# A change to a kernel

A Trainium2 kernel in raw Bass. Each change is traced through the code before it is run; then its result is given, and at the end why.

## The inputs

From the reference program:

~~~python
kernel_name = 'mk_seq_postln_d1_jaxref_r8_7f47a7'
~~~

The reference program's inputs, by name, type and shape:

~~~text
L0_attn_x_BSE: float32 [4, 1024, 128]
L0_attn_w_q: float32 [128, 16, 64]
L0_attn_w_k: float32 [128, 16, 64]
L0_attn_w_v: float32 [128, 16, 64]
L0_attn_w_o: float32 [128, 16, 64]
L0_ffn_W_exp: float32 [128, 512]
L0_ffn_b_exp: float32 [512]
L0_ffn_up_weights: float32 [9, 256, 2, 2]
L0_ffn_up_bias: float32 [512]
L0_ffn_down_weights: float32 [9, 256, 2, 2]
L0_ffn_W_con: float32 [512, 128]
L0_ffn_b_con: float32 [128]
L0_ffn_down_bias: float32 [128]
~~~

## The kernel

This version passes the check below. Parts that the changes do not touch are left out, as marked.

~~~python
from contextlib import ExitStack
import concourse.bass as bass
from concourse import mybir
from concourse.alu_op_type import AluOpType as ALU
ACT = mybir.ActivationFunctionType
F32 = mybir.dt.float32
F32R = mybir.dt.float32r
AX_X = mybir.AxisListType.X
P = 128
B, S, D = 4, 1024, 128
H, K = 16, 64
PAIRS = H // 2
UNITS = B * PAIRS
TILES = S // P
CH = 512
CHUNKS = S // CH
TPC = CH // P
HID = 512
HT = HID // P
STAGES = 9
BLOCK_STAGES = 7
DOWN_LAG = 4
EPS = 1e-5
LOWEST = -3.0e38
STEPS = [(qc, kt) for qc in range(CHUNKS) for kt in range(TPC * (qc + 1))]
NS = len(STEPS)
START = [max(0, kt * P - qc * CH) for qc, kt in STEPS]
DIAG = [kt >= TPC * qc for qc, kt in STEPS]
ND = sum(DIAG)
SUMS = [(2 if START[s] else 1) if STEPS[s][1] == 1 else int(STEPS[s][1] > 1) for s in range(NS)]
NA = sum(SUMS)
PRING = 9
LAST_OF = [max(s for s in range(NS) if STEPS[s][0] == qc) for qc in range(CHUNKS)]
FIRST_OF = [min(s for s in range(NS) if STEPS[s][0] == qc) for qc in range(CHUNKS)]
def diags_until(s):
    return sum(DIAG[:s])
def adds_until(s):
    return sum(SUMS[:s]) if s >= 0 else -sum(SUMS[s:])
def adds_reading(s):
    return adds_until(s + 2 if STEPS[s][1] == 0 else s + 1)
PV_AFTER = {1: [-5, -4, -3, -2, -1], 8: [0, 1, 2, 3], 9: [4, 5, 6]}
PV_LEFT = [s + NS for ss in PV_AFTER.values() for s in ss if s < 0]
assert sorted(s % NS for ss in PV_AFTER.values() for s in ss) == list(range(NS))
MAXES = [("max", ((h, 0, 0), (h, 1, 0))) for h in range(2)]
MAXES += [("max", ((h, qt, 0),)) for qt in range(2, TPC) for h in range(2)]
CHUNK0_MAXES = len(MAXES)
MAXES += [("max", ((0, TPC, 1), (1, TPC, 1)))]
MAXES += [("max", ((h, qt, part),)) for qt in range(TPC, TILES) for part in range(2) for h in range(2)
          if (qt, part) != (TPC, 1)]
BETWEEN, BEHIND, LATE = range(3)
FILL = [[[], [], []] for _ in range(NS)]
# ... lines 52 to 62 left out
COMPOSE_AFTER = [4, 5, 9]
RECIP_AFTER = 2
SCALE_AFTER = 6
OUT_AT = ((11, 1), (11, 2))
FILLERS = [(s, place, f) for s in range(NS) for place in range(3) for f in FILL[s][place]]
EARLY = ("proj", 0, 0)
LAST_PROJ = ("proj", 1, 1)
assert sum(f[0] == "max" for _, _, f in FILLERS) == len(MAXES)
STAGE_UNIT = [1 + 5 * n // 3 for n in range(2 * STAGES + 1)]
COMPOSE = {}
# ... lines 73 to 77 left out
NWORK, BLK = 4, 32
LAY_UNITS = TILES // 2
LAY_AT = (8, 2)
ONCE_AT = {("wo", 0): (1, 3, 2), ("wo", 1): (1, 6, 2), ("bias", 0): (0, 9, 2), ("con", 0): (0, 10, 2)}
EARLY_GROUPS = 2 * (B - 1)
LAST_NORM_AT = (1, 1)
LAST_RECIP, LAST_SCALE = 1, 3
FFN_PIECES = [(g * TPC, (g + 1) * TPC) for g in range(B * CHUNKS - 1)]
FFN_PIECES += [(B * TILES - TPC, B * TILES - 2), (B * TILES - 2, B * TILES)]
ACT_RESULTS = 3
X1_AT = {("x1", g): (UNITS - 1, g + 2 + 4 * (g > 2), 2) for g in range(EARLY_GROUPS)} | {("w2", 0): (UNITS - 1, 11, 2)}
NORMALISE_AT = {t: ((t // TILES + 1) * PAIRS + 3 + t % TILES, 10) for t in range((B - 2) * TILES)}
NORMALISE_AT |= {t: ((B - 1) * PAIRS + 3 + t % TILES // 2, 9 + t % 2) for t in range((B - 2) * TILES, (B - 1) * TILES)}
DEVIATION_AT = {(b + 1) * PAIRS + 2: b for b in range(B - 1)}
OUT_BACK = {0: 1, 1: 2}
# ... lines 93 to 114 left out
PREFETCH = [("proj", 0, 0), ("v", 0), ("proj", 1, 0), ("proj", 0, 1), ("v", 1), ("proj", 1, 1)] + MAXES + [("proj", 0, 0)]
SCHEDULE, NUMBER, n = [], {}, len(PREFETCH)
for u in range(UNITS):
    SCHEDULE.append([])
    for s, place, f in unit_fillers(u):
        SCHEDULE[u].append((s, place, f, n))
        NUMBER[u, f] = n
        n += 1
NUMBER |= {(-1 - (i == len(PREFETCH) - 1) * 0, f): i for i, f in enumerate(PREFETCH[:-1])}
NUMBER |= {(-2, EARLY): 0, (-1, EARLY): len(PREFETCH) - 1}
LAST_NORM, LAST_OUT = n, n + 1
def fillers_at(u, s, place):
    return [(f, n) for at, p, f, n in SCHEDULE[u] if (at, p) == (s, place)]
NSC = 2
assert 2 * NS % NSC == 0 and LAST_PROJ in PREFETCH
def butterfly_op(eng, y, sides, w, stage, rows, part):
# ... lines 131 to 133 left out
    terms = [w[:, :, :, :, i] if rows else w[:, :, :, i, :] for i in range(2)]
    if sides is None:
        sides = terms
    else:
# ... lines 138 to 140 left out
    src = pairs[:, :, :, part:part + 1].broadcast_to([y.shape[0], width // 2 // s, s, 2])
    return eng.tensor_tensor(sides[part], src, terms[part], ALU.mult)
def post_norm_layer(nc, x, w_q, w_k, w_v, w_o, W_exp, b_exp, up_w, up_b, down_w, W_con, b_con, down_b, out):
    ctx = ExitStack()
    with ctx:
        def sb(name, shape, dt=F32):
            return ctx.enter_context(nc.sbuf_tensor(name, shape, dt))
        def sem(name):
            return ctx.enter_context(nc.semaphore(name))
        X = sb("X", [P, B * TILES, D])
        XTH = sb("XTH", [P, 2 * S], F32R)
        XTL = sb("XTL", [P, 2 * S], F32R)
        WQKV = sb("WQKV", [P, 3, H * K])
        WOT = sb("WOT", [P, PAIRS, D])
        OT = sb("OT", [P, 3, CHUNKS, CH])
        QH = sb("QH", [P, 2, 2, S], F32R)
        QL = sb("QL", [P, 2, 2, S], F32R)
        KHL = sb("KHL", [P, 2, 2, S], F32R)
        KH1 = sb("KH1", [P, 2, 2, S], F32R)
        PR = sb("PR", [P, PRING, 2, CH])
        SUM = sb("SUM", [P, 3, 2, CH])
        VLO = sb("VLO", [P, 4, TPC, 2 * K])
        VHI = sb("VHI", [P, 2, TPC, 2 * K])
        WST = sb("WST", [P, 2, 2, P], F32R)
        WSV = sb("WSV", [P, 2, 2 * P], F32R)
        CMASK = sb("CMASK", [P, CH])
        IDN = sb("IDN", [P, P])
        ONES = sb("ONES", [P, K])
        R0 = sb("R0", [P, CH])
        R = sb("R", [P, CHUNKS, CH])
        RCOL = sb("RCOL", [P, 2, 4 * CH // P])
        RROW = nc.dram_tensor("RROW", [2, CHUNKS * CH], F32, kind="Internal").ap()
        MP = sb("MP", [P, 2 * TILES, 2])
        NEGM = sb("NEGM", [P, BLK])
        NROW = sb("NROW", [BLK, P])
        MV = sb("MV", [P, B * TILES, 2])
        BS = sb("BS", [P, TPC, 6])
        RSTD = sb("RSTD", [P, B * TILES])
        HALF = sb("HALF", [P, B * TILES])
        SHIFT = sb("SHIFT", [P, B * TILES])
        W1 = sb("W1", [P, HID])
        SW = sb("SW", [P, 2 * HID])
        W2 = sb("W2", [P, HT, D])
        BC = sb("BC", [P, D])
        BIAS1 = sb("BIAS1", [P, HT])
        ot_flat = OT[:, :, :, :].rearrange("p a q c -> p (a q c)")
        inner_w = [ot_flat[0:HT, st * 2 * P:(st + 1) * 2 * P] for st in range(BLOCK_STAGES)]
        BLOCKS = R[0:HT, 0, 0:P]
        w_raw = PR[:, :, :, :].rearrange("p a h c -> p (a h c)")
        wo_nat = ot_flat[:, BLOCK_STAGES * 2 * P:BLOCK_STAGES * 2 * P + PAIRS * P]
        wcon_nat = R[:, 1, :].rearrange("p (t d) -> p t d", t=HT)
        fly = SUM[:, :, :, :].rearrange("p a h c -> p (a h c)")
        block_scratch, row_scratch = fly[0:HT, 0:2 * P], fly[0:1, 0:2 * HID]
        outer_w = [fly[0:1, (1 + i) * 2 * CH:(2 + i) * 2 * CH] for i in range(STAGES - BLOCK_STAGES)]
        down_row = SW[:, 0:D]
        BROW = R0[0:1, :]
        w2t = W2[:, :, :].rearrange("p t d -> p (t d)")
        up_b_row = w2t[0:1, :]
        x1_hi_slots = [T[:, 0, h, c * CH:(c + 1) * CH] for T in (QH, QL) for h in range(2) for c in range(CHUNKS)]
        x1_lo_slots = [T[:, 0, h, c * CH:(c + 1) * CH] for T in (KHL, KH1) for h in range(2) for c in range(CHUNKS)]
        W1H = WST[:, :, :, :].rearrange("p a n c -> p (a n c)")
        W1L = WSV[:, :, :].rearrange("p a c -> p (a c)")
        wqkv_flat = WQKV[:, :, :].rearrange("p n c -> p (n c)")
        G = [rows[:, i * HT * CH:(i + 1) * HT * CH].rearrange("p (t c) -> p t c", t=HT)
             for rows, i in [(w_raw, i) for i in range(DOWN_LAG)] + [(wqkv_flat, 0)]]
        SC = [ctx.enter_context(nc.psum_tensor(f"SC{i}", [P, CH], F32)) for i in range(NSC)]
        O = [ctx.enter_context(nc.psum_tensor(f"O{i}", [P, CH], F32)) for i in range(2)]
        WORK = [ctx.enter_context(nc.psum_tensor(f"WORK{i}", [P, CH], F32)) for i in range(NWORK)]
# ... lines 209 to 211 left out
        in_rows, blocks_done, brow_in = sem("in_rows"), sem("blocks_done"), sem("brow_in")
        stage_in, composed = sem("stage_in"), sem("composed")
        consts_set = sem("consts_set")
        rows_set, ones_rows_set, bc_made = sem("rows_set"), sem("ones_rows_set"), sem("bc_made")
        idn_set = sem("idn_set")
        pool_passed, dve_passed = sem("pool_passed"), sem("dve_passed")
        pool_self, dve_self = sem("pool_self"), sem("dve_self")
        laid_made, laid_copied, xt_hi = sem("laid_made"), sem("laid_copied"), sem("xt_hi")
        half_set, eps_added = sem("half_set"), sem("eps_added")
        brow_made, rstd_made, w2_made, w2_copied = sem("brow_made"), sem("rstd_made"), sem("w2_made"), sem("w2_copied")
        weights_hi, weights_lo = sem("weights_hi"), sem("weights_lo")
        v_weights_hi, v_weights_lo = sem("v_weights_hi"), sem("v_weights_lo")
        work_ready = sem("work_ready")
        work_free = [sem(f"work_free{i}") for i in range(NWORK)]
        qk_hi = sem("qk_hi")
        dup_landed = [sem("dup_landed0"), sem("dup_landed1")]
        sums_out, sums_landed, recip_made = sem("sums_out"), sem("sums_landed"), sem("recip_made")
        recip_landed, inverse_landed = sem("recip_landed"), sem("inverse_landed")
        negm_made, nrow_made, m_landed = sem("negm_made"), sem("nrow_made"), sem("m_landed")
        scores_ready, exp_done, mask_done = sem("scores_ready"), sem("exp_done"), sem("mask_done")
        pv_done, add_done, o_free = sem("pv_done"), sem("add_done"), sem("o_free")
        h1_added, stats_made = sem("h1_added"), sem("stats_made")
        x1_made, x1t_made, x1t_copied = sem("x1_made"), sem("x1t_made"), sem("x1t_copied")
        x1t_hi, w1_hi, w1_lo = sem("x1t_hi"), sem("w1_hi"), sem("w1_lo")
        hid_ready, gelu_done, y_ready, h2_made = sem("hid_ready"), sem("gelu_done"), sem("y_ready"), sem("h2_made")
        out_made, act_out_made, out_stored = sem("out_made"), sem("act_out_made"), sem("out_stored")
        shift_mult, shift_made = sem("shift_mult"), sem("shift_made")
        EXP_CREDIT, PV_CREDIT, ADD_CREDIT, O_CREDIT = NSC, PRING, PRING + 2, 2
        lay_banks = [SC[0][:, :], SC[1][:, :]]
        hid_banks = [SC[0][:, :], SC[1][:, :], WORK[(LAST_NORM - 1) % NWORK][:, :],
                     WORK[LAST_NORM % NWORK][:, :]]
        y_banks = [WORK[LAST_OUT % NWORK], WORK[(LAST_OUT + 1) % NWORK]]
        x_tiles = x.rearrange("b (t p) d -> p (b t) d", p=P)
        out_tiles = out.rearrange("b (t p) d -> p (b t) d", p=P)
        def y_bank(tile):
            return O[0] if tile >= FFN_PIECES[-1][0] else y_banks[tile // TPC % 2]
        def tokens_of(u):
            return u // PAIRS % 2 * S
        def v_units(u):
            return (u + 1, 4, 0) if u % 2 else (u, 2, TPC)
        def values(u, kt):
            return VLO[:, u % 4, kt, :] if kt < TPC else VHI[:, u % 2, kt - TPC, :]
        def keys_of(part, qt):
            lo = part * CH
            return lo, min(CH, (qt + 1) * P - lo)
        def ones_sums(unit, qc):
            return SUM[:, (unit * CHUNKS + qc) % 3, :, :]
        def attended(pair, qc):
            return OT[:, pair % 3, qc, :]
        def prob(unit, s, n=None):
            qc, kt = STEPS[s]
            n = CH - START[s] if n is None else n
            return PR[:, (unit * NS + s) % PRING, :, 0:n]
        block = ctx.enter_context(nc.Block())
        @block.sync
        def _(sp):
            sp.dma_start(X[:, 0:TPC, :], x_tiles[:, 0:TPC, :]).then_inc(in_x[0], 16)
            weights = [w.rearrange("e h k -> e (h k)") for w in (w_q, w_k, w_v)]
            first = [P, P, 2 * P]
            for n, w in enumerate(weights):
                sp.dma_start(WQKV[:, n, 0:first[n]], w[:, 0:first[n]]).then_inc(in_first, 16)
            sp.dma_start(X[:, TPC:TILES, :], x_tiles[:, TPC:TILES, :]).then_inc(in_x[1], 16)
            sp.dma_start(BLOCKS, b_exp.rearrange("(a n) -> a n", a=HT)).then_inc(in_b, 16)
            sp.dma_start(up_b_row, up_b.rearrange("(a n) -> a n", a=1)).then_inc(in_b, 16)
            def stage_weights(n):
                if n > 0:
                    sp.wait_ge(composed, 3 * n)
                else:
                    sp.wait_ge(bc_made, 1)
                w, st = (up_w, n) if n < STAGES else (down_w, 2 * STAGES - 1 - n)
                src = w[st:st + 1].rearrange("a k i o -> a (k i o)").broadcast_to([P, 2 * HID])
                sp.dma_start(SW[:, :], src).then_inc(stage_in, 16)
            for st in range(STAGES):
# ... lines 285 to 287 left out
                else:
                    sp.dma_start(outer_w[st - BLOCK_STAGES], w).then_inc(in_rows, 16)
            for n, w in enumerate(weights):
                sp.dma_start(WQKV[:, n, first[n]:], w[:, first[n]:]).then_inc(in_w, 16)
            def copies(unit):
                par = unit % 2
# ... lines 294 to 304 left out
            def rows(unit):
                par = unit % 2
                sp.wait_ge(nrow_made, (unit + 1))
                dst = QL[K:K + 1, par, :, :].rearrange("a h (t c) -> a (h t) c", t=TILES)
                sp.dma_start(dst.bitcast(F32), NROW[0:2 * TILES, :].bitcast(F32)).then_inc(m_landed, 16)
            def inverses(unit):
                sp.wait_ge(sums_out, unit + 1)
                sp.dma_start(RCOL[:, 0, :], R0[0:P:P // 4, :].rearrange("a (p e) -> a p e", p=P // 4)).then_inc(sums_landed, 16)
                sp.wait_ge(recip_made, unit + 1)
                sp.wait_ge(o_free, unit * CHUNKS + O_CREDIT)
                sp.dma_start(RROW.rearrange("h (p e) -> (h p) e", p=K), RCOL[:, 1, :]).then_inc(recip_landed, 16)
                sp.wait_ge(recip_landed, unit * 16 + 16)
                for h in range(2):
                    sp.dma_start(R[h * K:(h + 1) * K, :, :].rearrange("p q c -> p (q c)"),
                                 RROW[h:h + 1, :].broadcast_to([K, CHUNKS * CH])).then_inc(inverse_landed, 16)
# ... lines 320 to 325 left out
            sp.wait_ge(blocks_done, 1)
            sp.dma_start(BROW, BLOCKS).then_inc(brow_in, 16)
            sp.dma_start(W1[:, :], W_exp).then_inc(in_exp, 16)
            sp.dma_start(X[:, TILES:2 * TILES, :], x_tiles[:, TILES:2 * TILES, :]).then_inc(in_x[2], 16)
            rows(0)
            for u in range(UNITS):
                if u + 1 < UNITS:
                    copies(u + 1)
                if u < 2:
                    sp.dma_start(X[:, (u + 2) * TILES:(u + 3) * TILES, :],
                                 x_tiles[:, (u + 2) * TILES:(u + 3) * TILES, :]).then_inc(in_x[u + 3], 16)
                if u > 0:
                    inverses(u - 1)
                if u + 1 < UNITS:
                    rows(u + 1)
                for n in range(2 * STAGES):
                    if STAGE_UNIT[n] - 1 == u:
                        stage_weights(n)
            inverses(UNITS - 1)
            sp.wait_ge(m_landed, 16 * UNITS)
            for c in range(CHUNKS):
                sp.wait_ge(dup_landed[c], 64 * UNITS)
            for n, (first, end) in enumerate(FFN_PIECES):
                if n < ACT_RESULTS:
                    sp.wait_ge(out_made, end)
                else:
                    sp.wait_ge(act_out_made, end - FFN_PIECES[ACT_RESULTS][0])
                sp.dma_start(out_tiles[:, first:end, :], X[:, first:end, :]).then_inc(out_stored, 16)
            sp.wait_ge(out_stored, 16 * len(FFN_PIECES))
        @block.gpsimd
        def _(pool):
            nc.gpsimd.memset(IDN[:], 0.0).then_inc(pool_self, 1)
            nc.gpsimd.memset(CMASK[:], 0.0).then_inc(pool_self, 1)
            pool.wait_ge(pool_self, 1)
            nc.gpsimd.affine_select(out=IDN[:], in_=IDN[:], compare_op=ALU.not_equal, fill=1.0, base=0,
                                    pattern=[[-1, P]], channel_multiplier=1).then_inc(idn_set, 1)
            pool.wait_ge(pool_self, 2)
            nc.gpsimd.affine_select(out=CMASK[:, CH - P:], in_=CMASK[:, CH - P:], compare_op=ALU.is_ge, fill=LOWEST,
                                    base=0, pattern=[[-1, P]], channel_multiplier=1).then_inc(consts_set, 1)
            nc.gpsimd.memset(ONES[:], 1.0).then_inc(consts_set, 1)
            nc.gpsimd.memset(HALF[:], -0.5).then_inc(half_set, 1)
            pool.wait_ge(half_set, 1)
            nc.gpsimd.memset(KH1[K:P, :, :, :].bitcast(F32), 1.0).then_inc(ones_rows_set, 1)
            pool.wait_ge(ones_rows_set, 1)
            pool.sem_inc(add_done, ADD_CREDIT)
            pool_n = 2
            pool.wait_ge(in_b, 32)
            pool.wait_ge(in_rows, 16 * STAGES)
            for st in range(STAGES):
                y, scratch, w = (BLOCKS, block_scratch, inner_w[st]) if st < BLOCK_STAGES else \
                    (BROW, row_scratch, outer_w[st - BLOCK_STAGES])
                if st == BLOCK_STAGES:
                    pool.sem_inc(blocks_done, 1)
                    pool.wait_ge(brow_in, 16)
                for part in range(3):
                    butterfly_op(nc.gpsimd, y, scratch, w, st, True, part).then_inc(pool_self, 1)
                    pool_n += 1
                    if part > 0:
                        pool.wait_ge(pool_self, pool_n)
            nc.gpsimd.tensor_tensor(BROW[:, :], BROW[:, :], up_b_row, ALU.add).then_inc(brow_made, 1)
            fill = nc.gpsimd.to_reg(0.0)
            def mask(unit, s):
                if not DIAG[s]:
                    return
                pool.wait_ge(exp_done, (unit * (2 * NS) + (2 * s + 2 + EXP_CREDIT)))
                pool.sem_inc(pool_passed, 1)
                tri = prob(unit, s, P)
                nc.gpsimd.affine_select(out=tri, in_=tri, compare_op=ALU.is_ge, fill=fill, base=0,
                                        pattern=[[0, 2], [1, P]], channel_multiplier=-1).then_inc(mask_done, 1)
            def add(unit, s):
                qc, kt = STEPS[s]
                if kt == 0:
                    return
                if DIAG[s]:
                    pool.wait_ge(mask_done, (unit * (ND) + diags_until(s + 1)))
                else:
                    pool.wait_ge(exp_done, (unit * (2 * NS) + (2 * s + 2 + EXP_CREDIT)))
                total = ones_sums(unit, qc)[:, :, START[s]:]
                if kt > 1:
                    pool.wait_ge(add_done, (unit * (NA) + (adds_until(s) + ADD_CREDIT)))
                    nc.gpsimd.tensor_tensor(total, total, prob(unit, s), ALU.add).then_inc(add_done, 1)
                    return
                if unit + qc > 1:
                    pool.wait_ge(sums_out, unit - 1 + qc)
                first = prob(unit, FIRST_OF[qc])
                if START[s]:
                    pool.sem_inc(pool_passed, 1)
                    nc.gpsimd.tensor_copy(ones_sums(unit, qc)[:, :, 0:START[s]], first[:, :, 0:START[s]]).then_inc(add_done, 1)
                nc.gpsimd.tensor_tensor(total, first[:, :, START[s]:], prob(unit, s), ALU.add).then_inc(add_done, 1)
            def compose(n):
                st, part = n // 3, n % 3
                if n == 0:
                    pool.wait_ge(in_exp, 16)
                if n == 3 * STAGES:
                    pool.wait_ge(con_copied, 1)
                if part == 0:
                    pool.wait_ge(stage_in, 16 * (st + 1))
                if n > 0 and part != 1:
                    pool.wait_ge(composed, n)
                y, stage = (W1[:, :], st) if st < STAGES else (w2t, 2 * STAGES - 1 - st)
                butterfly_op(nc.gpsimd, y, None, SW[:, :], stage, st < STAGES, part).then_inc(composed, 1)
            deviations = [0]
            def deviation(lo, hi):
                rs = RSTD[:, lo:hi]
                nc.gpsimd.tensor_scalar(rs, MV[:, lo:hi, 1], EPS, None, ALU.add).then_inc(eps_added, 1)
                deviations[0] += 1
                pool.wait_ge(eps_added, deviations[0])
                nc.gpsimd.tensor_tensor(rs, rs, HALF[:, 0:hi - lo], ALU.pow).then_inc(rstd_made, 1)
            for u in range(UNITS):
                if u in DEVIATION_AT:
                    b = DEVIATION_AT[u]
                    pool.wait_ge(stats_made, (b + 1) * TILES)
                    deviation(b * TILES, (b + 1) * TILES)
                for s in range(NS):
                    mask(u, s)
                    if s > 0:
                        add(u, s - 1)
                    for n in COMPOSE.get((u, s), []):
                        compose(n)
                add(u, NS - 1)
            pool.wait_ge(stats_made, B * TILES)
            deviation((B - 1) * TILES, B * TILES)
            for n, (first, end) in enumerate(FFN_PIECES):
                pool.wait_ge(x1_made, min(end, B * TILES))
                pool.wait_ge(stats_made, B * TILES + end)
                deviation(first, end)
                if n >= ACT_RESULTS:
                    pool.wait_ge(rstd_made, B + n + 1)
                    nc.gpsimd.tensor_tensor(SHIFT[:, first:end], MV[:, first:end, 0], RSTD[:, first:end],
                                            ALU.mult).then_inc(shift_mult, 1)
                    pool.wait_ge(shift_mult, n - ACT_RESULTS + 1)
                    nc.gpsimd.tensor_scalar(SHIFT[:, first:end], SHIFT[:, first:end], -1.0, None,
                                            ALU.mult).then_inc(shift_made, 1)
        @block.tensor
        def _(pe):
            def lay(n):
                pe.wait_ge(in_x[n], 16)
                for i in range(TPC):
                    t = nc.tensor.transpose(lay_banks[n][:, i * P:(i + 1) * P], X[:, n * TPC + i, :], IDN[:])
                t.then_inc(laid_made, 1)
            pe.wait_ge(idn_set, 1)
            for n in range(CHUNKS):
                lay(n)
            def take_work(at):
                if at >= NWORK:
                    pe.wait_ge(work_free[at % NWORK], at // NWORK)
                return WORK[at % NWORK]
            def evacuated(at):
                pe.wait_ge(work_free[at % NWORK], (at // NWORK + 1))
            def filler(u, f, at):
                w = take_work(at)
                if f[0] == "proj":
                    _, n, c = f
                    unit = u + 1 + (f == EARLY)
                    if f == EARLY:
                        pe.wait_ge(weights_lo, unit + 1)
                    cols = slice(tokens_of(unit) + c * CH, tokens_of(unit) + (c + 1) * CH)
                    nc.tensor.matmul(w[:, :], WST[:, 0, n, :], XTH[:, cols], start=True, stop=False)
                    nc.tensor.matmul(w[:, :], WST[:, 1, n, :], XTH[:, cols], start=False, stop=False)
# ... lines 485 to 509 left out
                elif f[0] == "lay":
                    pe.wait_ge(in_x[f[1] + 1], 16)
                    for i in range(2):
                        t = nc.tensor.transpose(w[:, i * P:(i + 1) * P], X[:, f[1] * TILES + 2 * f[2] + i, :], IDN[:])
                elif f[0] == "out":
                    _, qc, last = f
# ... lines 516 to 529 left out
                elif f[0] == "con":
                    pe.wait_ge(in_con, 16)
                    for i in range(HT):
                        t = nc.tensor.transpose(w[:, i * P:(i + 1) * P], wcon_nat[:, i, :], IDN[:])
                elif f[0] == "bias":
                    pe.wait_ge(brow_made, 1)
                    for i in range(HT):
# ... lines 537 to 545 left out
            def norm(w, unit):
                pe.wait_ge(add_done, (unit + 1) * NA + ADD_CREDIT)
                M = P // 4
                for h in range(2):
                    for qc in range(CHUNKS):
                        at_row = (h * CHUNKS + qc) * M
                        t = nc.tensor.matmul(w[at_row:at_row + M, :], ONES[:, 0:M], ones_sums(unit, qc)[:, h, :],
                                             start=True, stop=True)
                t.then_inc(work_ready, 1)
# ... lines 555 to 570 left out
            def fill(u, s, place):
                for f, n in fillers_at(u, s, place):
                    filler(u, f, n)
# ... lines 574 to 587 left out
            def window(u):
                for s in range(NS):
                    scores(u, s)
                    fill(u, s, BEHIND)
                    for ps in PV_AFTER.get(s, []):
                        if ps >= 0:
                            pv(u, ps)
                        elif u > 0:
                            pv(u - 1, NS + ps)
                    fill(u, s, LATE)
            pe.wait_ge(consts_set, 2)
            pe.wait_ge(ones_rows_set, 1)
            for n, f in enumerate(PREFETCH):
                for c in range(CHUNKS):
                    if f in (("proj", 0, c), ("v", c)):
# ... lines 603 to 608 left out
            def transpose_x1(g):
                for i in range(TPC):
                    pe.wait_ge(x1_made, g * TPC + i + 1)
                    t = nc.tensor.transpose(O[g % 2][:, i * P:(i + 1) * P], X[:, g * TPC + i, :], IDN[:])
                t.then_inc(x1t_made, 1)
# ... lines 614 to 626 left out
            def down(g):
# ... lines 628 to 633 left out
                for i in range(TPC):
                    for t_ in range(HT):
                        t = nc.tensor.matmul(y_bank(g * TPC + i)[:, i * P:(i + 1) * P], G[g % (DOWN_LAG + 1)][:, t_, i * P:(i + 1) * P],
                                             W2[:, t_, :], start=t_ == 0, stop=t_ == HT - 1)
                    if any(end == g * TPC + i + 1 for _, end in FFN_PIECES):
                        t.then_inc(y_ready, 1)
            pe.wait_ge(exp_done, UNITS * 2 * NS + EXP_CREDIT)
# ... lines 641 to 655 left out
        def _(act):
            def hi(dst, src):
                return nc.scalar.activation(dst, src, ACT.Copy)
            def stage_weights(unit):
                col = unit % PAIRS * P
                hi(WST[:, 0, :, :], WQKV[:, 0:2, col:col + P]).then_inc(weights_hi, 1)
            def stage_v_weights(unit):
                col = unit % PAIRS * P
                hi(WSV[:, 0, :], WQKV[:, 2, col:col + 2 * P]).then_inc(v_weights_hi, 1)
            nc.scalar.preload_act_table_set("natural_log_exp_and_others")
            def lay(n):
                act.wait_ge(laid_made, n + 1)
                hi(XTH[:, n * CH:(n + 1) * CH], lay_banks[n]).then_inc(xt_hi, 1)
            act.wait_ge(in_first, 48)
            stage_weights(0)
            lay(0)
            stage_v_weights(0)
            lay(1)
            def evacuate(u, f, at):
                w, free = WORK[at % NWORK], work_free[at % NWORK]
                if f[0] in ("max", "out", "w2", "wo", "con", "bias"):
                    return
                act.wait_ge(work_ready, at + 1)
                if f[0] == "x1":
                    hi(x1_hi_slots[f[1]], w[:, :]).then_inc(x1t_hi, 1)
                    return
                if f[0] == "proj":
# ... lines 683 to 685 left out
                    T = QH if n == 0 else KHL
                    hi(T[0:K, nxt, 0, cols], w[0:K, :])
                    hi(T[K:P, nxt, 1, cols], w[K:P, :]).then_inc(qk_hi, 1)
                elif f[0] == "v":
                    unit, slots, tile = v_units(u)
                    if f[1] == 0 and u > 0:
                        act.wait_ge(pv_done, (u - u % 2) * NS + PV_CREDIT)
                    V = VHI if tile else VLO
                    dst = V[:, unit % slots:unit % slots + 2, 2 * f[1]:2 * f[1] + 2, :].rearrange("p u t k -> p t u k")
# ... lines 695 to 698 left out
                else:
                    act.wait_ge(sums_landed, (u - 1) * 16 + 16)
                    nc.scalar.activation(R0[:, :], w[:, :], ACT.Copy).then_inc(sums_out, 1)
                    act.wait_ge(sums_out, u)
                    act.sem_inc(free, 1)
            def exp(unit, s, h):
                qc, kt = STEPS[s]
                n, use = CH - START[s], 2 * s + h
                act.wait_ge(scores_ready, (unit * (2 * NS) + (use + 1)))
                if h == 0:
                    before, back = (s - PRING, 0) if s >= PRING else (s - PRING + NS, -NA)
                    act.wait_ge(pv_done, (unit * (NS) + (s + 1 - PRING + PV_CREDIT)))
                    act.wait_ge(add_done, (unit * (NA) + (adds_reading(before) + back + ADD_CREDIT)))
                nc.scalar.activation(prob(unit, s)[:, h, :], SC[use % NSC][:, 0:n], ACT.Exp,
                                     scale=K ** -0.5).then_inc(exp_done, 1)
            def staged(u, f):
                if f == LAST_PROJ:
                    if u < 0:
                        act.wait_ge(in_w, 48)
                    stage_weights(u + 2)
                if f == ("v", 1) and u % 2 == 0 and u + 2 < UNITS:
                    stage_v_weights(u + 2)
            act.wait_ge(rows_set, 1)
            for n, f in enumerate(PREFETCH):
                evacuate(-2 if n == 0 else -1, f, n)
                staged(-1, f)
            for u in range(UNITS):
                for s in range(NS):
                    exp(u, s, 0)
                    if (u, s) == W1_SPLIT_AT:
                        act.wait_ge(composed, 3 * STAGES)
                        hi(W1H, W1[:, :]).then_inc(w1_hi, 1)
                    for place in range(3):
                        for f, n in fillers_at(u, s, place):
                            evacuate(u, f, n)
                            if f != LAST_PROJ or u + 2 < UNITS:
                                staged(u, f)
                        if place == BETWEEN:
                            exp(u, s, 1)
            evacuate(UNITS, ("norm", 1), LAST_NORM)
            for g in range(B * CHUNKS):
                for t_ in range(HT):
                    act.wait_ge(hid_ready, g * HT + t_ + 1)
                    if t_ == 0 and g > DOWN_LAG:
                        act.wait_ge(y_ready, g - DOWN_LAG)
                    nc.scalar.activation(G[g % (DOWN_LAG + 1)][:, t_, :], hid_banks[t_], ACT.Gelu,
                                         bias=BIAS1[:, t_:t_ + 1]).then_inc(gelu_done, 1)
                n = g - (EARLY_GROUPS - 2)
                if 0 <= n < B * CHUNKS - EARLY_GROUPS:
                    act.wait_ge(x1t_made, n + 1)
                    hi(x1_hi_slots[EARLY_GROUPS + n], O[(EARLY_GROUPS + n) % 2][:, :]).then_inc(x1t_hi, 1)
            for n in range(ACT_RESULTS, len(FFN_PIECES)):
                act.wait_ge(shift_made, n - ACT_RESULTS + 1)
                for t in range(*FFN_PIECES[n]):
                    nc.scalar.activation(X[:, t, :], X[:, t, :], ACT.Identity, scale=RSTD[:, t:t + 1],
                                         bias=SHIFT[:, t:t + 1]).then_inc(act_out_made, 1)
        @block.vector
        def _(dve):
            links = [0]
            def link(op):
                links[0] += 1
                op.then_inc(dve_self, 1)
                dve.wait_ge(dve_self, links[0])
            def lo(dst, src, hi_part):
                return nc.vector.tensor_tensor(dst, src, hi_part.bitcast(F32), ALU.subtract)
            nc.vector.memset(QL[K:P, :, :, :].bitcast(F32), 0.0)
            nc.vector.memset(NEGM[:], 0.0)
            nc.vector.memset(MP[:], LOWEST).then_inc(rows_set, 1)
            def lay(n):
                dve.wait_ge(xt_hi, n + 1)
                lo(XTL[:, n * CH:(n + 1) * CH], lay_banks[n], XTH[:, n * CH:(n + 1) * CH]).then_inc(laid_copied, 1)
            def stage_low(unit):
                col = unit % PAIRS * P
                dve.wait_ge(weights_hi, unit + 1)
                lo(WST[:, 1, :, :], WQKV[:, 0:2, col:col + P], WST[:, 0, :, :]).then_inc(weights_lo, 1)
            def stage_v_low(unit):
                col = unit % PAIRS * P
                dve.wait_ge(v_weights_hi, unit // 2 + 1)
                lo(WSV[:, 1, :], WQKV[:, 2, col:col + 2 * P], WSV[:, 0, :]).then_inc(v_weights_lo, 1)
            stage_low(0)
            lay(0)
            stage_v_low(0)
            lay(1)
            for cr, n in ((exp_done, EXP_CREDIT), (pv_done, PV_CREDIT), (o_free, O_CREDIT)):
                dve.sem_inc(cr, n)
            def consume(u, f, at):
                w = WORK[at % NWORK]
                free = work_free[at % NWORK]
                if f[0] == "proj":
                    _, n, c = f
                    unit = u + 1 + (f == EARLY)
                    nxt = unit % 2
                    done = {(0, 0): 1, (1, 0): 2, (0, 1): 3, (1, 1): 4}[(n, c)]
                    dve.wait_ge(qk_hi, unit * 4 + done)
# ... lines 793 to 801 left out
                elif f[0] == "max":
# ... lines 803 to 805 left out
                    for h, qt, part in pieces:
                        _, n = keys_of(part, qt)
                        cell = MP[:, h * TILES + qt, part:part + 1]
                        cols = w[:, at_col:at_col + n]
                        at_col += n
                        if (part + 1) * TPC > qt:
                            op = nc.vector.tensor_tensor_reduce(cols, cols, CMASK[:, CH - n:], 1.0, LOWEST,
                                                                ALU.add, ALU.max, cell)
                        else:
                            op = nc.vector.tensor_reduce(cell, cols, AX_X, ALU.max)
                    op.then_inc(free, 1)
                    if f == MAXES[-1]:
                        dve.wait_ge(free, at // NWORK + 1)
                        nc.vector.tensor_reduce(NEGM[:, 0:2 * TILES], MP[:, :, :], AX_X, ALU.max,
                                                negate=True).then_inc(negm_made, 1)
                        dve.wait_ge(negm_made, u + 2)
                        if u >= 0:
                            dve.wait_ge(m_landed, (u + 1) * 16)
                        for b in range(0, P, BLK):
                            op = nc.vector.transpose(NROW[:, b:b + BLK], NEGM[b:b + BLK, :])
                        op.then_inc(nrow_made, 1)
                elif f[0] == "lay":
# ... lines 828 to 830 left out
                elif f[0] == "out":
                    _, qc, last = f
                    first = last // PAIRS * TILES + qc * TPC
                    dve.wait_ge(work_ready, at + 1)
                    xs = X[:, first:first + TPC, :]
                    nc.vector.tensor_tensor(xs, w[:, :].rearrange("p (t d) -> p t d", t=TPC), xs, ALU.add).then_inc(free, 1)
                    if last % PAIRS < PAIRS - 1:
                        return
                    dve.wait_ge(free, at // NWORK + 1)
                    for t in range(first, first + TPC):
                        nc.vector.bn_stats(BS[:, t - first, :], X[:, t, :]).then_inc(h1_added, 1)
                    dve.wait_ge(h1_added, first + TPC)
                    for t in range(first, first + TPC):
                        nc.vector.bn_aggr(MV[:, t, :], BS[:, t - first, :]).then_inc(stats_made, 1)
                elif f[0] == "x1":
                    g = f[1]
# ... lines 847 to 851 left out
                elif f[0] == "wo":
                    dve.wait_ge(work_ready, at + 1)
                    nc.vector.tensor_copy(WOT[:, f[1] * TPC:(f[1] + 1) * TPC, :],
                                          w[:, :].rearrange("p (t d) -> p t d", t=TPC)).then_inc(free, 1)
                elif f[0] == "con":
                    dve.wait_ge(work_ready, at + 1)
                    nc.vector.tensor_copy(w2t, w[:, :]).then_inc(con_copied, 1)
                    dve.wait_ge(con_copied, 1)
                    dve.sem_inc(free, 1)
                elif f[0] == "bias":
                    dve.wait_ge(in_bc, 32)
                    nc.vector.tensor_tensor(BC[:, :], BC[:, :], down_row, ALU.add).then_inc(bc_made, 1)
                    dve.wait_ge(work_ready, at + 1)
                    nc.vector.tensor_copy(BIAS1[:, :], w[:, 0:HT]).then_inc(free, 1)
                    dve.wait_ge(bc_made, 1)
                elif f[0] == "w2":
                    dve.wait_ge(work_ready, at + 1)
                    nc.vector.tensor_copy(w2t, w[:, :]).then_inc(free, 1)
            def add_bc(g):
                xs = X[:, g * TPC:(g + 1) * TPC, :]
                bc = BC[:, :].rearrange("p (a d) -> p a d", a=1).broadcast_to([P, TPC, D])
                link(nc.vector.tensor_tensor(xs, xs, bc, ALU.add))
            def normalise_tile(t, done):
                nc.vector.tensor_scalar(X[:, t, :], X[:, t, :], MV[:, t, 0:1], RSTD[:, t:t + 1],
                                        ALU.subtract, ALU.mult).then_inc(done, 1)
            def normalise(g, done):
                for t in range(g * TPC, (g + 1) * TPC):
                    normalise_tile(t, done)
            def recip(unit):
                dve.wait_ge(sums_landed, unit * 16 + 32)
                nc.vector.reciprocal(RCOL[:, 1, :], RCOL[:, 0, :]).then_inc(recip_made, 1)
            def scale(unit):
                dve.wait_ge(inverse_landed, unit * 32 + 32)
                for qc in range(CHUNKS):
                    nc.vector.tensor_tensor(attended(unit, qc), O[qc][:, :], R[:, qc, :], ALU.mult).then_inc(o_free, 1)
            def window(u):
                for s in range(NS):
# ... lines 889 to 904 left out
                    for t, when in NORMALISE_AT.items():
                        if when == (u, s):
                            dve.wait_ge(rstd_made, t // TILES + 1)
                            normalise_tile(t, x1_made)
            dve.wait_ge(consts_set, 1)
            for n, f in enumerate(PREFETCH):
                if f[0] != "v":
                    consume(-2 if n == 0 else -1, f, n)
                if f == LAST_PROJ:
                    stage_low(1)
            def copy_x1t(g):
                dve.wait_ge(x1t_hi, g + 1)
                lo(x1_lo_slots[g], O[g % 2][:, :], x1_hi_slots[g]).then_inc(x1t_copied, 1)
                add_bc(g)
            for u in range(UNITS):
                window(u)
            recip(UNITS - 1)
            scale(UNITS - 1)
            for qc in range(CHUNKS):
                consume(UNITS + qc, ("out", qc, UNITS - 1), LAST_OUT + qc)
            def residual(n):
                first, end = FFN_PIECES[n]
                at = first % TPC * P
                dve.wait_ge(y_ready, n + 1)
                xs = X[:, first:end, :]
                y = y_bank(first)[:, at:at + (end - first) * P].rearrange("p (t d) -> p t d", t=end - first)
                nc.vector.tensor_tensor(xs, y, xs, ALU.add).then_inc(h2_made, 1)
                dve.wait_ge(h2_made, n + 1)
                for t in range(first, end):
                    nc.vector.bn_stats(BS[:, t % TPC, :], X[:, t, :]).then_inc(h1_added, 1)
                dve.wait_ge(h1_added, B * TILES + end)
                for t in range(first, end):
                    nc.vector.bn_aggr(MV[:, t, :], BS[:, t % TPC, :]).then_inc(stats_made, 1)
            def result(n):
                dve.wait_ge(rstd_made, B + n + 1)
                normalise(n, out_made)
            dve.wait_ge(rstd_made, B)
            for g in range(EARLY_GROUPS, B * CHUNKS):
                normalise(g, x1_made)
            for n in range(len(FFN_PIECES)):
                residual(n)
                if 0 < n <= ACT_RESULTS:
                    result(n - 1)
                if n + EARLY_GROUPS < B * CHUNKS:
                    copy_x1t(n + EARLY_GROUPS)
_INS = ["L0_attn_x_BSE", "L0_attn_w_q", "L0_attn_w_k", "L0_attn_w_v", "L0_attn_w_o", "L0_ffn_W_exp", "L0_ffn_b_exp",
        "L0_ffn_up_weights", "L0_ffn_up_bias", "L0_ffn_down_weights", "L0_ffn_W_con", "L0_ffn_b_con",
        "L0_ffn_down_bias"]
_OUTS = [((B, S, D), "float32")]
def kernel(**inputs):
    import numpy as _np
    import concourse.bacc as _bacc
    from concourse import mybir as _mybir
    from concourse.bass_utils import run_bass_kernel_spmd as _run
    nc = _bacc.Bacc("TRN2", target_bir_lowering=False, num_devices=1)
    arrays, args = {}, []
    for name in _INS:
        a = _np.ascontiguousarray(inputs[name])
        arrays[f"in_{name}_dram"] = a
        args.append(nc.dram_tensor(f"in_{name}_dram", a.shape, _mybir.dt.from_np(a.dtype), kind="ExternalInput").ap())
    for i, (shape, dtype) in enumerate(_OUTS):
        dt = _mybir.dt.from_np(_np.dtype(dtype))
        args.append(nc.dram_tensor(f"out_{i}_dram", shape, dt, kind="ExternalOutput").ap())
    post_norm_layer(nc, *args)
    r = _run(nc, [arrays], core_ids=[0])
    got = tuple(r.results[0][f"out_{i}_dram"] for i in range(len(_OUTS)))
    return got[0]
~~~

## The check

Each version is built for the chip and then run in the instruction-level simulator with its race detector on. The run must end, and the outputs must be finite and agree with the reference within bounds. A version can fail by a data race, a semaphore race, a deadlock, NaN or inf, wrong values, a read of memory that it has not written, or a refusal by the build. The simulator fills memory that was never written with NaN and refuses most reads of bytes that still belong to an earlier tile.

## Change 1, to the kernel above

~~~diff
--- before.py
+++ after.py
@@ -178,6 +178,7 @@
         RSTD = sb("RSTD", [P, B * TILES])
         HALF = sb("HALF", [P, B * TILES])
         SHIFT = sb("SHIFT", [P, B * TILES])
+        EPSC = sb("EPSC", [P, 1])
         W1 = sb("W1", [P, HID])
         SW = sb("SW", [P, 2 * HID])
         W2 = sb("W2", [P, HT, D])
@@ -235,7 +236,7 @@
         x1t_hi, w1_hi, w1_lo = sem("x1t_hi"), sem("w1_hi"), sem("w1_lo")
         hid_ready, gelu_done, y_ready, h2_made = sem("hid_ready"), sem("gelu_done"), sem("y_ready"), sem("h2_made")
         out_made, act_out_made, out_stored = sem("out_made"), sem("act_out_made"), sem("out_stored")
-        shift_mult, shift_made = sem("shift_mult"), sem("shift_made")
+        eps_set, std_made, shift_made = sem("eps_set"), sem("std_made"), sem("shift_made")
         EXP_CREDIT, PV_CREDIT, ADD_CREDIT, O_CREDIT = NSC, PRING, PRING + 2, 2
         lay_banks = [SC[0][:, :], SC[1][:, :]]
         hid_banks = [SC[0][:, :], SC[1][:, :], WORK[(LAST_NORM - 1) % NWORK][:, :],
@@ -349,7 +350,8 @@
                 if n < ACT_RESULTS:
                     sp.wait_ge(out_made, end)
                 else:
-                    sp.wait_ge(act_out_made, end - FFN_PIECES[ACT_RESULTS][0])
+                    sp.wait_ge(act_out_made, end - FFN_PIECES[ACT_RESULTS][0] - (n - ACT_RESULTS + 1))
+                    sp.wait_ge(out_made, ACT_RESULTS * TPC + n - ACT_RESULTS + 1)
                 sp.dma_start(out_tiles[:, first:end, :], X[:, first:end, :]).then_inc(out_stored, 16)
             sp.wait_ge(out_stored, 16 * len(FFN_PIECES))
         @block.gpsimd
@@ -445,17 +447,10 @@
                 add(u, NS - 1)
             pool.wait_ge(stats_made, B * TILES)
             deviation((B - 1) * TILES, B * TILES)
-            for n, (first, end) in enumerate(FFN_PIECES):
+            for first, end in FFN_PIECES[:ACT_RESULTS]:
                 pool.wait_ge(x1_made, min(end, B * TILES))
                 pool.wait_ge(stats_made, B * TILES + end)
                 deviation(first, end)
-                if n >= ACT_RESULTS:
-                    pool.wait_ge(rstd_made, B + n + 1)
-                    nc.gpsimd.tensor_tensor(SHIFT[:, first:end], MV[:, first:end, 0], RSTD[:, first:end],
-                                            ALU.mult).then_inc(shift_mult, 1)
-                    pool.wait_ge(shift_mult, n - ACT_RESULTS + 1)
-                    nc.gpsimd.tensor_scalar(SHIFT[:, first:end], SHIFT[:, first:end], -1.0, None,
-                                            ALU.mult).then_inc(shift_made, 1)
         @block.tensor
         def _(pe):
             def lay(n):
@@ -747,9 +742,15 @@
                 if 0 <= n < B * CHUNKS - EARLY_GROUPS:
                     act.wait_ge(x1t_made, n + 1)
                     hi(x1_hi_slots[EARLY_GROUPS + n], O[(EARLY_GROUPS + n) % 2][:, :]).then_inc(x1t_hi, 1)
+            nc.scalar.preload_act_table_set("sqrt_and_others")
+            act.wait_ge(eps_set, 1)
             for n in range(ACT_RESULTS, len(FFN_PIECES)):
+                first, end = FFN_PIECES[n]
+                act.wait_ge(stats_made, B * TILES + end)
+                nc.scalar.activation(RSTD[:, first:end], MV[:, first:end, 1], ACT.Sqrt,
+                                     bias=EPSC[:, 0:1]).then_inc(std_made, 1)
                 act.wait_ge(shift_made, n - ACT_RESULTS + 1)
-                for t in range(*FFN_PIECES[n]):
+                for t in range(first, end - 1):
                     nc.scalar.activation(X[:, t, :], X[:, t, :], ACT.Identity, scale=RSTD[:, t:t + 1],
                                          bias=SHIFT[:, t:t + 1]).then_inc(act_out_made, 1)
         @block.vector
@@ -763,6 +764,7 @@
                 return nc.vector.tensor_tensor(dst, src, hi_part.bitcast(F32), ALU.subtract)
             nc.vector.memset(QL[K:P, :, :, :].bitcast(F32), 0.0)
             nc.vector.memset(NEGM[:], 0.0)
+            nc.vector.memset(EPSC[:], EPS).then_inc(eps_set, 1)
             nc.vector.memset(MP[:], LOWEST).then_inc(rows_set, 1)
             def lay(n):
                 dve.wait_ge(xt_hi, n + 1)
@@ -938,6 +940,14 @@
             def result(n):
                 dve.wait_ge(rstd_made, B + n + 1)
                 normalise(n, out_made)
+            def shared_result(n):
+                first, end = FFN_PIECES[n]
+                dve.wait_ge(std_made, n - ACT_RESULTS + 1)
+                nc.vector.reciprocal(RSTD[:, first:end], RSTD[:, first:end]).then_inc(rstd_made, 1)
+                dve.wait_ge(rstd_made, B + n + 1)
+                nc.vector.scalar_tensor_tensor(SHIFT[:, first:end], MV[:, first:end, 0], -1.0,
+                                               RSTD[:, first:end], ALU.mult, ALU.mult).then_inc(shift_made, 1)
+                normalise_tile(end - 1, out_made)
             dve.wait_ge(rstd_made, B)
             for g in range(EARLY_GROUPS, B * CHUNKS):
                 normalise(g, x1_made)
@@ -945,6 +955,8 @@
                 residual(n)
                 if 0 < n <= ACT_RESULTS:
                     result(n - 1)
+                if n >= ACT_RESULTS:
+                    shared_result(n)
                 if n + EARLY_GROUPS < B * CHUNKS:
                     copy_x1t(n + EARLY_GROUPS)
 _INS = ["L0_attn_x_BSE", "L0_attn_w_q", "L0_attn_w_k", "L0_attn_w_v", "L0_attn_w_o", "L0_ffn_W_exp", "L0_ffn_b_exp",
~~~

### Trace

1. The hunks in order:
 - SBUF: `EPSC` `[P, 1]` is added.
 - Semaphores: `shift_mult` goes; `eps_set` and `std_made` come.
 - SP: for n >= 3 the `act_out_made` target changes and an `out_made` wait is added.
 - Pool: the tail covers pieces 0..2 only. The waits on `x1_made`, `stats_made`, `rstd_made` and `shift_mult` for pieces 3..8 go with the removed code.
 - ACT: a preload of `sqrt_and_others`, a wait on `eps_set`, Sqrt from `MV` into `RSTD`, and Identity on all but the last tile of a piece.
 - DVE: a memset of `EPSC`; a new `shared_result(n)` does reciprocal, SHIFT and the last tile, and is called for n >= 3.

2. Space. X 16384, XTH and XTL 16384, WQKV 12288, WOT 4096, OT 12288, and QH/QL/KHL/KH1 65536 give 126976. PR 36864, SUM 12288, VLO and VHI 12288, WST and WSV 4096, CMASK 2048, IDN and ONES 768, R0 2048 and R 4096 bring 201472. RCOL, MP and NEGM 384, NROW 512, MV 256, BS 96, RSTD/HALF/SHIFT 384, W1 2048, SW 4096, W2 2048, BC 512 and BIAS1 16 bring 211824 bytes. The Trainium skill's SBUF page gives 224 KiB less 16 KiB of scratch, 212992 bytes. `EPSC` adds 4 bytes, or 32 if padded, and about 1,000 remain. One more semaphore on a list of under a hundred fits the 256 on the core, of which some are reserved.

3. Pieces: 0..6 are four tiles each, then (28,30) and (30,32), nine in all. `ACT_RESULTS` = 3, so piece 3 is tiles 12..15.

4. Is `EPSC` written before ACT reads it? `nc.vector.memset(EPSC[:], EPS).then_inc(eps_set, 1)` is the only writer, and `act.wait_ge(eps_set, 1)` precedes every Sqrt. The `rows_set` increment stays on the later MP memset.

5. Does ACT read finished variances? For n = 3 it waits `stats_made` >= 32 + 16 = 48. DVE gives 32 increments in the attention part and then one per tile in `residual`, so 48 is the `bn_aggr` of tile 15. n = 6 waits for 60 and n = 8 for 64, the final total. Each wait needs exactly the named piece.

6. Pool used to wait on `x1_made` before overwriting `RSTD`. Can Sqrt overwrite `RSTD[:, 12:16]` while the first normalisation still reads it? `normalise_tile(t, x1_made)` signals PE, whose printed `transpose_x1` waits on it for groups 6 and 7. For earlier groups the `x1` filler's PE lines are left out. The printed code still has all those normalisations on DVE before `residual(3)`, and VectorE is a strict FIFO; `stats_made` 48 comes from a far later DVE instruction. The WAR is covered. The earlier Pool writer of those columns was awaited by DVE through `rstd_made` before normalising.

7. Can `rstd_made` be met by the wrong increments, now that Pool and DVE both raise it? Pool makes 4 first-norm deviations and 3 for pieces 0..2, total 7. At n = 3 DVE runs `residual(3)`, then `result(2)`, which waits for B + 3 = 7, and only then `shared_result(3)`. Its reciprocal makes 8 and the next wait is for 8. Thus all Pool increments have been observed before the first DVE one. n = 5 waits for 10, n = 8 for 13; each comes from DVE alone.

8. RAW inside `shared_result(3)`. Reciprocal reads `RSTD` after `std_made` >= 1, which ACT raises on the Sqrt. `scalar_tensor_tensor` reads the reciprocal after `rstd_made` >= 8. Its `MV` input was awaited by ACT through `stats_made` and returned through `std_made`. The VectorE page warns that consecutive operations do not make a same-engine read safe; here each dependent read has a semaphore before it. `normalise_tile(15, out_made)` reads `RSTD` and `MV`, both already covered, and does not read SHIFT.

9. ACT's reads. `shift_made` >= 1 follows the DVE wait on 8, so both SHIFT and `RSTD` are ready. ACT handles tiles 12, 13, 14 and DVE tile 15: disjoint columns of X. For (28,30) ACT takes 28 and DVE 29. The residual's X write was awaited by `h2_made` before the statistics.

10. Is the arithmetic unchanged? Sqrt(var + EPS), then reciprocal, equals the old power of -0.5 up to rounding. SHIFT = (mean * -1) * rstd, and Identity gives x * rstd - mean * rstd. DVE's tile subtracts the mean and multiplies. The ScalarE page steers away from `Rsqrt` and measures Sqrt errors of tens of ULP on [1,2), far below a visible shift.

11. Store waits. For n = 3, `act_out_made` >= 16 - 12 - 1 = 3 and `out_made` >= 13. n = 6: 28 - 12 - 4 = 12 and 16. n = 7: 30 - 12 - 5 = 13 and 17. n = 8: 32 - 12 - 6 = 14 and 18. Increments are 3 per full piece, then 1 and 1, giving 14; and 12 + 6 = 18. Both counts match, and each semaphore has one incrementing engine.

12. Can the new cycle between ACT and DVE stall? DVE blocks in `shared_result(3)` until ACT finishes all eight Gelu groups. By then `copy_x1t(6)` and `copy_x1t(7)` have run, at n = 0 and 1, and `h2_made` is 4. ACT's group 7 needs `y_ready` >= 3, already below the 4 met by `residual(3)`. Two alternating `y_banks` would let PE proceed through `down(5)` with four residuals done. PE's exact waits and interleaving are in left-out lines; `DOWN_LAG` 4 and the five-slot `G` place `down(3)` beside group 7, not `down(6)` before it. No printed line asks for `h2_made` 5 before the last Gelu.

13. Later trips: ACT waits for stats of piece 4, DVE has left `shared_result(3)`, and `residual(4)` needs only PE. DVE then waits for Sqrt 2, which ACT issues after its Identities on piece 3. Those need nothing further from DVE. The handshake advances through n = 8.

14. Legality. Sqrt takes a `[P, 1]` SBUF bias and a strided `[P, 4]` or `[P, 2]` input. The DVE operands all start at partition 0, in SBUF, fp32. The set name is one the ScalarE page lists; its notes put identity-like functions in every set. Gelu already relies on loads placed by the compiler, so this preload does not select a wrong table for Identity.

15. Weighing: the riskiest new access is the ACT overwrite of `RSTD` and its return to DVE, closed by `act.wait_ge(stats_made, B * TILES + end)` and `dve.wait_ge(std_made, n - ACT_RESULTS + 1)`. The shared `rstd_made` is closed by the wait for 7 in `result(2)`. The residual doubt is the left-out PE order in step 12. The forecast is a pass.

Verdict before the run: it passes the check (chance of passing: 85 in 100).

### Result

The version passed the check. It also gave the right result on a Trainium2 chip.

## Why change 1 passed

A near version failed with a data race:

~~~text
RaceCondition: Single-core race (core 0)
READ(X) without proper synchronization with prior op WRITE(X) which is DVE instruction #2060, but this READ is only synchronized with DVE instructions through #2059. The current op is SDMA packets on HWDGE queue of SP (qSPDynamicHW) engines 0,1,2,3,4,5,6,7,8,9,10,11,12,13,14,15 (#464 on engine 0).
[cut]
~~~

From that version to this one:

~~~diff
--- before.py
+++ after.py
@@ -954,8 +954,8 @@
             for n in range(len(FFN_PIECES)):
                 residual(n)
+                if 0 < n <= ACT_RESULTS:
+                    result(n - 1)
                 if n >= ACT_RESULTS:
                     shared_result(n)
-                if 0 < n <= ACT_RESULTS:
-                    result(n - 1)
                 if n + EARLY_GROUPS < B * CHUNKS:
                     copy_x1t(n + EARLY_GROUPS)
~~~

`out_made` is one counter with no tile identity, so SP's waits are right only if DVE raises it in store order. At n = 3 `result(n - 1)` runs before `shared_result(n)`. The increments then run: tiles 0 to 11 give 1 to 12, tile 15 gives 13, and the later shared tiles give 14 to 18. SP's `sp.wait_ge(out_made, end)` for piece 2 is 12, which here means tile 11 is done. Piece 3 waits for 13, plus 3 on `act_out_made`.

In the near version `shared_result(3)` runs first. Tile 15 gives 9, tiles 8, 9 and 10 give 10, 11 and 12, and tile 11 gives 13. SP's wait for 12 passes after tile 10, and its DMA reads `X[:, 8:12, :]`. The message fits: the SP DMA's read of X needs DVE instruction #2060 but is ordered only through #2059. The message names no tile, so tile 11's normalisation is the likely write. The rule is from the code: a threshold proves only that many increments in the order given. The message confirms the missing order. The near version on a chip: not run.

The trace in hindsight. The forecast was right. Step 11 decided the store side: its targets 3/13, 12/16, 13/17 and 14/18 and the totals 14 and 18 recount correctly. It checked the waits from n = 3 on, but not that tile 15's increment must come after the twelve increments that piece 2's wait for 12 counts, which is the place that breaks in the near version. Step 7 did state that order, "then `result(2)`", but used it only for `rstd_made`. Step 12 rested on left-out PE lines and guessed from `DOWN_LAG` where `down(3)` falls; the passing run settles that no deadlock occurs there in the simulator, and the chip result shows the run ends there too.

To carry over. When a change adds increments to a semaphore that a DMA issuer already waits on for earlier pieces, list the increments in the producer's program order and check every older threshold against it, as well as the new ones and the total.
